# A change to a kernel

A Trainium2 kernel in raw Bass. Each change is traced through the code before it is run; then its result is given, and at the end why.

## The inputs

The reference program's inputs, by name, type and shape:

~~~text
x: float32 [64, 32, 256]
itok_B_1_198: int32 [64]
itok_B_0_6: int32 [64]
itok_Bx257_0_4111: int32 [64, 257]
itok_B_37_3939: int32 [64]
itok_B_0_3: int32 [64]
L0_cond_weights: float32 [200, 32, 32]
L0_ffn_W1: float32 [1024, 256]
L0_ffn_W2: float32 [256, 1024]
L0_ffn_W3: float32 [1024, 256]
L1_cond_W: float32 [256, 256]
L1_cond_A: float32 [8, 16, 256]
L1_cond_Bm: float32 [8, 256, 16]
L1_cond_scalings: float32 [8]
L1_ffn_gate: float32 [256, 32]
L1_ffn_gate_up_proj: float32 [32, 256, 192]
L1_ffn_down_proj: float32 [32, 96, 256]
L2_cond_Wq: float32 [256, 256]
L2_cond_Wk: float32 [128, 256]
L2_cond_Wv: float32 [128, 256]
L2_cond_Wo: float32 [256, 256]
L2_cond_q_norm_scale: float32 [32]
L2_cond_k_norm_scale: float32 [32]
L2_cond_k_blocks: float32 [4112, 4, 16, 32]
L2_cond_v_blocks: float32 [4112, 4, 16, 32]
L2_ffn_Wr: float32 [256, 1]
L2_ffn_br: float32 [1]
L2_ffn_W1: float32 [256, 1024]
L2_ffn_b1: float32 [1024]
L2_ffn_W2: float32 [1024, 256]
L2_ffn_b2: float32 [256]
L3_cond_W_base: float32 [256, 256]
L3_cond_Wt: float32 [256, 256]
L3_cond_A: float32 [4, 16, 256]
L3_cond_B_w: float32 [4, 256, 16]
L3_cond_Wp: float32 [256, 256]
L3_cond_scaling: float32 [4]
L3_ffn_gate_w: float32 [8, 256]
L3_ffn_w1: float32 [8, 352, 256]
L3_ffn_w2: float32 [8, 256, 176]
L3_ffn_shared_gate_up_w: float32 [1408, 256]
L3_ffn_shared_down_w: float32 [256, 704]
L3_ffn_shared_gate_w: float32 [1, 256]
~~~

## The kernel

This version passes the check below. Parts that the changes do not touch are left out, as marked.

~~~python
from contextlib import ExitStack
import numpy as np
import concourse.bass as bass
from concourse import mybir
ALU = mybir.AluOpType
ACT = mybir.ActivationFunctionType
F32 = mybir.dt.float32
BF16 = mybir.dt.bfloat16
FR = mybir.dt.float32r
I32 = mybir.dt.int32
X = mybir.AxisListType.X
P = 128
B, S, D = 64, 32, 256
T = B * S
KD = D // P
NT = T // P
CH = 512
NCH = T // CH
TPC = CH // P
BPT, BPC = P // S, CH // S
H0 = 1024
E1, K1, F1 = 32, 4, 96
E3, K3, F3, FS = 8, 2, 176, 704
R = 16
G, GS, HD = 4, 2, 32
BLOCK, WINDOW, NBLK, NROWS = 16, 128, 257, 4112
WB = WINDOW // BLOCK + S // BLOCK + 1
WK = WB * BLOCK
NEWB = S // BLOCK + 1
SEGS = NEWB * B
WG = 8
WGR = WG * WB
ROW = BLOCK * 2 * G * HD
KW = G * HD
SEL = 4
H2 = 1024
EPS = 1e-6
FAR = float(2 ** 17)
MASKED = -1e30
def pieces(total):
    return [min(P, total - a) for a in range(0, total, P)]
class Moe:
    def __init__(self, experts, chosen, shared, rank, total, step0, chunk0, acc0, piece0, split_down, high0):
        self.E, self.K, self.Z = experts, chosen, rank
        self.EW = experts + shared
        self.RW = self.EW + self.EW % 2
        self.shared = shared
        self.total = total
        self.widths = pieces(total)
        self.M = len(self.widths)
        self.step0, self.chunk0, self.acc0, self.piece0 = step0, chunk0, acc0, piece0
        self.split_down, self.high0 = split_down, high0
        self.links = 18 if shared else 16
M0 = H0 // P
SLOTS = 3
# ... lines 56 to 59 left out
TAIL_LINKS = 17
O_CREDIT = 16
MAGIC = 1.5 * 2 ** 23
TWO_PI_HI = 6.28125
TWO_PI_LO = float(2 * np.pi - 6.28125)
def constants():
# ... lines 66 to 72 left out
    seg_j, seg_b = np.repeat(np.arange(NEWB), B), np.tile(np.arange(B), NEWB)
    c = np.arange(WK)
    sel_t, sel_b = np.repeat(np.arange(TPC), BPT * SEL), np.tile(np.repeat(np.arange(BPT), SEL), TPC)
    def rows(x):
        return np.broadcast_to(np.asarray(x, np.float32).reshape(1, -1), (P, np.size(x)))
    late = {
# ... lines 79 to 87 left out
        "rank": rows(np.tile(np.arange(SEL), TPC * BPT)),
# ... lines 89 to 103 left out
    def sels(L, owner):
        x = np.zeros((P, L.M * P), np.float32)
        for j in range(3):
            x[j * L.EW + owner, np.arange(L.total)] = 1
        return x
# ... lines 109 to 115 left out
    def pack(d):
        at, out, o = {}, [], 0
        for name, x in d.items():
            x = np.asarray(x, np.float32).reshape(P, -1)
            at[name] = (o, x.shape[1])
            o += x.shape[1]
            out.append(x)
        return at, np.ascontiguousarray(np.concatenate(out, axis=1))
    return pack(late), pack(first), pack(cast)
class Chain:
    def __init__(self, eng, sem, base=0):
        self.eng, self.sem, self.base, self.n = eng, sem, base, 0
    def link(self, ins):
        self.n += 1
        ins.then_inc(self.sem, 1)
        self.eng.wait_ge(self.sem, self.base + self.n)
def build(nc, a):
    (late_at, _), (first_at, _), (cast_at, _) = constants()
    with ExitStack() as ctx:
        base = {}
        def sb(name, shape, dt=F32):
            base[name] = -(-nc.sbuf_base // 32) * 32
            return ctx.enter_context(nc.sbuf_tensor(name, shape, dt))
        def rounded(name, host, word, shape):
            assert word % 8 == 0
            return nc.alloc_sbuf_tensor_at(name, [P] + shape, FR, offset=base[host] + 4 * word).ap()
        def sem(name):
            return ctx.enter_context(nc.semaphore(name))
        ps = ctx.enter_context(nc.psum_tensor("ps", [P, 8, 512], F32))
        newblk = nc.dram_tensor("newblk", (SEGS, ROW), F32).ap()
        tab_d = nc.dram_tensor("tab_d", (B, WB), F32).ap()
        dest_d = nc.dram_tensor("dest_d", (B, NEWB * BLOCK), F32).ap()
        tok_d = nc.dram_tensor("tok_d", (B, S), I32).ap()
# ... lines 149 to 151 left out
        big = sb("big", [P, 2 * KD * N3 + L3.M * D])
        l1_gate = big[:, 0:KD * N1].rearrange("p (k n) -> p k n", k=KD)
        l1_up = big[:, KD * N1:2 * KD * N1].rearrange("p (k n) -> p k n", k=KD)
        l3_gate = big[:, 0:KD * N3].rearrange("p (k n) -> p k n", k=KD)
        l3_up = big[:, KD * N3:2 * KD * N3].rearrange("p (k n) -> p k n", k=KD)
        l3_down = big[:, 2 * KD * N3:].rearrange("p (m n) -> p m n", n=D)
        stage = big[:, 0:2 * ROW].rearrange("p (j n) -> p j n", j=2)
        rest = big[:, 2 * ROW:]
        early = sb("early", [P, 12288])
# ... lines 161 to 182 left out
        F = {n: mid[:, 3072 + o:3072 + o + w] for n, (o, w) in first_at.items()}
# ... lines 184 to 186 left out
        wqkv = mid[:, 0:1024].rearrange("p (k n) -> p k n", k=KD)
# ... lines 188 to 195 left out
        l1_gateh, l1_gatel = rounded("l1_gateh", "early", 0, [KD, N1]), rounded("l1_gatel", "big", 0, [KD, N1])
        l1_uph = [rounded("l1_uph0", "yT", 0, [N1]), rounded("l1_uph1", "mid", 0, [N1])]
        l1_upl = rounded("l1_upl", "big", KD * N1, [KD, N1])
        l3_gateh, l3_gatel = rounded("l3_gateh", "early", 0, [KD, N3]), rounded("l3_gatel", "big", 0, [KD, N3])
        l3_uph, l3_upl = rounded("l3_uph", "early", KD * N3, [KD, N3]), rounded("l3_upl", "big", KD * N3, [KD, N3])
        l3_down2 = [rounded("l3_downh", "mid", 0, [L3.M, D]), rounded("l3_downl", "big", 2 * KD * N3, [L3.M, D])]
        late = sb("late", [P, sum(w for _, w in late_at.values())])
        C = {n: late[:, o:o + w] for n, (o, w) in late_at.items()}
# ... lines 204 to 218 left out
        work = sb("work", [P, 2560])
        silu = work[:, 0:1536].rearrange("p (s n) -> p s n", s=SLOTS)
        hid = [work[:, 1536:2048], work[:, 2048:2560], mid[:, 4096:4608]]
        hidh = [rounded("hidh0", "work", 1536, [CH]), rounded("hidh1", "work", 2048, [CH]),
                rounded("hidh2", "mid", 4096, [CH])]
        hidh3 = hidh[0:2] + [rounded("hidh3", "yT", 1024, [CH])]
        hidl = rounded("hidl", "mid", 4608, [SLOTS, CH])
        prod = work[:, 2048:2560]
        wdiag = work[:, 0:2048].rearrange("p (i n) -> p i n", n=P)
        raw3 = work[:, 0:1280].rearrange("p (k n) -> p k n", k=KD)
        ycur = sb("ycur", [P, KD, CH])
        yhigh = rounded("yhigh", "ycur", 0, [KD, CH])
        ylow1 = rounded("ylow1", "mid", 3072, [KD, CH])
        ylow3 = rounded("ylow3", "yT", 0, [KD, CH])
        routerh = sb("routerh", [P, KD * L1.EW], FR)
        routerl = sb("routerl", [P, KD * L1.EW], FR)
# ... lines 235 to 247 left out
        awt = sb("awt", [P, KD, 64])
        wpb = sb("wpb", [64, D])
# ... lines 250 to 279 left out
        names = ("late cast x xrows cond w0 w2 small1 big1 down1 ints first small2 small2b l2w raw3 big3 sel3 kvt "
# ... lines 281 to 283 left out
                 "chain1 chain3 chain2 prep amask tabst tabld destst destld tokst tokld seggot segst rowps "
                 "rowsb trig angles fold folds foldg xs_ready qkv_ready squared ssq_ready root_ready v_ready "
                 "normed gained rot_ready roped qps_ready qsb_ready scattered ropesteps qklinks "
                 "curidx curidx2 gold0 gold1 gnew0 gnew1 shuf0 shuf1 kt_ps kt_sb qbd_ready s_ps nb_ready p_ready rr_ready pn_ready "
                 "pt_ps pt_sb o_ps o_sb qzero ytok_ps ytok_sb ldiag_ready lrow_ps lex_ready lexe_ready "
                 "pick_ready fx_ps fx_sb pwt_ps pwt_sb h_ps h_sb outl_ps outl_sb fin_ready fint_ps fint_sb s_out "
                 "stdlinks mlinks qkv_end passed ylow_ready hfull_ready hhigh_ready w0h w0l downh1 w1h w1l w3h w3l wqkv gu_done routed3 rowused masked keys").split()
        s = {n: sem(n) for n in names}
        def split_matmul(out, weights, rows, start, stop):
            (wh, wl), (xh, xl) = weights, rows
            for n, (w, x) in enumerate(((wh, xh), (wh, xl), (wl, xh))):
                last = nc.tensor.matmul(out, w, x, start=start and n == 0,
                                        stop=stop and n == 2)
            return last
        def pe_gate_up(m, w, gate, up, ylow=ylow1):
            cols = slice(m * P, m * P + w)
            for bank, weights in ((m % 2, gate), (2 + m % 2, up)):
                for k in range(KD):
                    last = split_matmul(ps[0:w, bank, :], [x[:, cols] for x in weights[k]],
                                        (yhigh[:, k, :], ylow[:, k, :]), k == 0, k == KD - 1)
            last.then_inc(s["gu_ready"], 1)
        def pe_down(pe, m, w, down, split, step, last_m, high=hidh):
            pe.wait_ge(s["hid_ready"], step + m + 1)
            for d in range(KD):
                cols = slice(d * P, (d + 1) * P)
                if not split:
                    last = nc.tensor.matmul(ps[:, 6 + d, :], down[0:w, m, cols], hid[m % SLOTS][0:w, :],
                                            start=(m == 0), stop=(m == last_m))
                else:
                    last = split_matmul(ps[:, 6 + d, :], [x[0:w, m, cols] for x in down],
                                        (high[m % SLOTS][0:w, :], hidl[0:w, m % SLOTS, :]), m == 0, m == last_m)
            if m == last_m:
                last.then_inc(s["acc_ready"], 1)
        def act_high(act, m, w, step, high=hidh):
            act.wait_ge(s["hfull_ready"], step + m + 1)
            nc.scalar.activation(high[m % SLOTS][0:w, :], silu[0:w, m % SLOTS, :], ACT.Copy)\
                .then_inc(s["hhigh_ready"], 1)
        def dve_low(dve, m, w, step, high=hidh):
            dve.wait_ge(s["hhigh_ready"], step + m + 1)
            nc.vector.tensor_tensor(hidl[0:w, m % SLOTS, :], silu[0:w, m % SLOTS, :], high[m % SLOTS][0:w, :],
                                    ALU.subtract).then_inc(s["hid_ready"], 1)
        def act_silu(act, m, w, step):
            act.wait_ge(s["gu_ready"], step + m + 1)
            nc.scalar.activation(silu[0:w, m % SLOTS, :], ps[0:w, m % 2, :], ACT.Silu).then_inc(s["silu_ready"], 1)
        def dve_residual(dve, tc, acc0):
            dve.wait_ge(s["acc_ready"], tc + acc0 + 1)
            for d in range(KD):
                cols = xT[:, d, bass.ds(tc * CH, CH)]
                last = nc.vector.tensor_tensor(cols, ps[:, 6 + d, :], cols, ALU.add)
            last.then_inc(s["acc_used"], 1)
# ... lines 334 to 356 left out
            def spread(m):
                w = L.widths[m]
                nc.tensor.matmul(ps[0:w, 4 + m % 2, :], selb[0:3 * L.EW, m * P:m * P + w], partsT[0:3 * L.EW, :],
                                 start=True, stop=True).then_inc(s["w_ready"], 1)
# ... lines 361 to 385 left out
        def moe_act(act, L, tc):
            step, n = tc * L.M + L.step0, tc + L.chunk0
            act.wait_ge(s["y_ready"], n + 1)
            for d in range(KD):
                last = nc.scalar.activation(yhigh[:, d, :], ps[:, 2 + d, :], ACT.Copy)
            last.then_inc(s["ycur_ready"], 1)
            act.wait_ge(s["shifted"], n + 1)
            last = nc.scalar.activation(rt[1][:, 0:TPC * L.E], rt[0][:, 0:TPC * L.E], ACT.Exp)
            if L.shared:
                last = nc.scalar.activation(rcol[:, 3, :], rcol[:, 4, :], ACT.Exp, scale=-1.0)
            last.then_inc(s["exp_ready"], 1)
            act_silu(act, 0, L.widths[0], step)
            act_silu(act, 1, L.widths[1], step)
            act.wait_ge(s["partsT_ready"], n + 1)
            nc.scalar.activation(partsT[0:3 * L.EW, :], ps[:, 5, :].bitcast(BF16)[0:3 * L.EW, 0:CH],
                                 ACT.Copy).then_inc(s["partsT_used"], 1)
            for m in range(2, L.M):
                if L.split_down:
                    for h in range(0 if m == 2 else m - 1, m):
                        act_high(act, h, L.widths[h], tc * L.M + L.high0, hidh3)
                act_silu(act, m, L.widths[m], step)
            if L.split_down:
                act_high(act, L.M - 1, L.widths[-1], tc * L.M + L.high0, hidh3)
        def moe_dve(dve, L, li, tc, chain_sem):
# ... lines 410 to 422 left out
            E, EW = L.E, L.EW
            flat = TPC * E
            def tiles(x, e=E):
                return x[:, 0:TPC * e].rearrange("p (t e) -> p t e", t=TPC)
            def over(col, e=E):
                return col.broadcast_to([P, TPC, e])
# ... lines 429 to 431 left out
            nc.vector.sem_inc(s["passed"], 1)
# ... lines 433 to 474 left out
                    nc.vector.tensor_tensor(row, row, ps[0:w, 4 + m % 2, :], ALU.mult).then_inc(s["hfull_ready"], 1)
# ... lines 476 to 480 left out
        SC = 1.0 / 16.0
        block = ctx.enter_context(nc.Block())
        TURNED = 16 * 2 * BPT
        @block.sync
        def _(sp):
            nc.sync.sem_inc(s["shuf1"], TURNED)
# ... lines 487 to 510 left out
            sp.dma_start(rest[0:B, 4402:4450], dest_d).then_inc(s["destld"], 16)
            sp.wait_ge(s["tokst"], 1)
            sp.dma_start(tok_d, rest[0:B, 4450:4482].bitcast(I32)).then_inc(s["tokld"], 16)
            sp.wait_ge(s["tokld"], 16)
            with nc.allow_non_contiguous_dma(reason="2048 words"):
                sp.dma_start(tok_i[:, :], tok_d.rearrange("(i b) t -> (b t) i", b=BPT)).then_inc(s["tokld"], 16)
            sp.wait_ge(s["seggot"], 32)
            sp.dma_start(newblk[0:P, :], stage[:, 0, :]).then_inc(s["segst"], 16)
            sp.dma_start(newblk[P:SEGS, :], stage[0:B, 1, :]).then_inc(s["segst"], 16)
            sp.wait_ge(s["segst"], 32)
            sp.wait_ge(s["tokst"], 1)
            sp.dma_start(l1_gate, a["gate1"]).then_inc(s["big1"], 16)
            sp.dma_start(l1_up, a["up1"]).then_inc(s["big1"], 16)
            sp.wait_ge(s["acc_used"], NCH)
            sp.dma_start(l1_down, a["down1"]).then_inc(s["down1"], 16)
            sp.wait_ge(s["acc_used"], 2 * NCH)
            sp.dma_start(mid[:, 0:1024], a["l2w"][:, 0:1024]).then_inc(s["wqkv"], 16)
            k0 = first_at["key"][0]
            assert first_at["keyless"][0] == k0 + WK
            sp.dma_start(zm[:, 0:2 * WK], a["first"][:, k0:k0 + 2 * WK]).then_inc(s["keys"], 16)
            sp.dma_start(mid[:, 1024:5632], a["l2w"][:, 1024:5632]).then_inc(s["l2w"], 16)
            sp.dma_start(big[:, 0:2 * KD * N3], a["gu3"]).then_inc(s["big3"], 16)
            sp.wait_ge(s["masked"], 1)
            with sp.Fori(0, NCH) as tc:
                for t in range(TPC):
                    slot = t % 2
                    sp.wait_ge(s["gnew0" if slot == 0 else "gnew1"], (tc * 2 + t // 2 + 1) * 16)
                    nc.sync.sem_inc(s["passed"], 1)
                    sp.wait_ge(s["o_ps"], tc * BPC + (O_CREDIT - BPC + BPT * (t + 1)))
                    for q in range(BPT):
                        for h, (i0, i1) in enumerate(((0, 6), (6, WB))):
                            sp.dma_start(kv2[t][0:(i1 - i0) * BLOCK, h, q, :],
                                         kvw[slot * 64 + q * WB + i0:slot * 64 + q * WB + i1, :, :])\
                                .then_inc(s["shuf0" if slot == 0 else "shuf1"], 16)
            sp.wait_ge(s["acc_used"], 3 * NCH)
            sp.dma_start(raw3, a["raw3"]).then_inc(s["raw3"], 16)
            sp.dma_start(l3_down, a["down3"]).then_inc(s["big3"], 16)
            with sp.Fori(0, NCH) as tc:
                sp.wait_ge(s["acc_used"], tc + 3 * NCH + 1)
                sp.dma_start(a["out"][:, :, bass.ds(tc * CH, CH)], xT[:, :, bass.ds(tc * CH, CH)])\
                    .then_inc(s["s_out"], 16)
            sp.wait_ge(s["s_out"], 16 * NCH)
        @block.gpsimd
        def _(pool):
            def gather(out, src, idx, signal, **kw):
                nc.gpsimd.indirect_dma_start(
                    out=out, out_offset=None, in_=src, in_offset=bass.IndirectOffsetOnAxis(ap=idx, axis=0), **kw
                ).then_inc(signal, 16)
            nc.gpsimd.memset(work[:, 0:2048], 0.0).then_inc(s["wzero"], 1)
            pool.wait_ge(s["condx"], 1)
            for i in range(NT):
                gather(wrows[:, i, :], a["cond_w"], cond_x[:, i:i + 1], s["wrows"])
            o1, o2 = cast_at["identb"][0], cast_at["sel1"][0]
            pool.dma_start(identb[:, :], a["cast"][:, o1:o1 + P]).then_inc(s["castb"], 16)
            pool.dma_start(tselb[:, :, :], a["cast"][:, o1 + P:o2].rearrange("p (q n) -> p q n", q=BPT))\
                .then_inc(s["castb"], 16)
            pool.dma_start(selb[:, :], a["cast"][:, o2:o2 + L1.M * P]).then_inc(s["castb"], 16)
            pool.wait_ge(s["condidx"], 1)
            gather(stage[:, 0, :], a["cache"], seg_i[:, 0:1], s["seggot"])
            gather(stage[0:B, 1, :], a["cache"], seg_i[0:B, 1:2], s["seggot"])
            pool.wait_ge(s["segst"], 32)
            pool.wait_ge(s["tokld"], 32)
            for c in range(NCH):
                pool.wait_ge(s["roped"], c + 1)
                pool.wait_ge(s["v_ready"], c + 1)
                for t in range(TPC):
                    i = c * TPC + t
# ... lines 578 to 580 left out
                    ).then_inc(s["scattered"], 16)
                pool.wait_ge(s["scattered"], (c + 1) * (16 * TPC))
            pool.wait_ge(s["scattered"], 16 * NT)
            pool.wait_ge(s["qkv_end"], 1)
            nc.gpsimd.memset(Qbd, 0.0).then_inc(s["qzero"], 1)
            pool.wait_ge(s["qzero"], 1)
            o3 = cast_at["sel3"][0]
            pool.dma_start(selb[:, 0:L3.M * P], a["cast"][:, o3:o3 + L3.M * P]).then_inc(s["sel3"], 16)
            def old_blocks(t):
                slot = t % 2
                gather(early[slot * 64:slot * 64 + BPT * WB, 0:ROW], a["cache"], cur_i[0:BPT * WB, 4 + t:5 + t],
                       s["gold0" if slot == 0 else "gold1"])
            def new_blocks(tc, t):
                slot = t % 2
                pool.wait_ge(s["gold0" if slot == 0 else "gold1"], (tc * 2 + t // 2 + 1) * 16)
                nc.gpsimd.sem_inc(s["passed"], 1)
                gather(early[slot * 64:slot * 64 + BPT * WB, 0:ROW], newblk, cur_i[0:BPT * WB, 8 + t:9 + t],
                       s["gnew0" if slot == 0 else "gnew1"], bounds_check=SEGS - 1, oob_is_err=False)
            with pool.Fori(0, NCH) as tc:
                nc.gpsimd.tensor_copy(cur_i[0:BPT * WB, 4:8], win_i[:, bass.ds(tc * TPC, TPC)])
                nc.gpsimd.tensor_copy(cur_i[0:BPT * WB, 8:12], new_i[:, bass.ds(tc * TPC, TPC)])\
                    .then_inc(s["curidx2"], 1)
                pool.wait_ge(s["curidx2"], tc + 1)
                nc.gpsimd.sem_inc(s["passed"], 1)
                for t in range(TPC):
                    if t >= 1:
                        new_blocks(tc, t - 1)
                        pool.wait_ge(s["shuf0" if t % 2 == 0 else "shuf1"],
                                     (tc * 2 + t // 2) * TURNED + (TURNED if t % 2 else 0))
                        nc.gpsimd.sem_inc(s["passed"], 1)
                    old_blocks(t)
                new_blocks(tc, TPC - 1)
                pool.wait_ge(s["shuf0"], (tc * 2 + 2) * TURNED)
                pool.wait_ge(s["gnew1"], (tc * 2 + 2) * 16)
                nc.gpsimd.sem_inc(s["passed"], 1)
        @block.scalar
        def _(act):
            act.wait_ge(s["folds"], 1)
            nc.scalar.activation(sinb[:], sinb[:], ACT.Sin)
            nc.scalar.activation(cosb[:], cosb[:], ACT.Sin).then_inc(s["trig"], 1)
            for g in range(0, 8, 2):
                act.wait_ge(s["y0"], g + 1)
# ... lines 623 to 625 left out
            act.wait_ge(s["w0"], 16)
            nc.scalar.activation(l0_high, early[:, 0:4096], ACT.Copy).then_inc(s["w0h"], 1)
            act.wait_ge(s["had"], 1)
            nc.scalar.activation(l0_down2[0], ps[:, 0:4, :].rearrange("p c (m n) -> p (c m) n", n=D), ACT.Copy).then_inc(s["down0"], 1)
            with act.Fori(0, NCH) as tc:
                act.wait_ge(s["gu_done"], tc + 1)
                nc.scalar.activation(yhigh, yT[:, :, bass.ds(tc * CH, CH)], ACT.Copy).then_inc(s["ycur_ready"], 1)
                for m in range(M0 + 1):
                    if m >= 1:
                        act_high(act, m - 1, P, tc * M0)
                    if m < M0:
                        act_silu(act, m, P, tc * M0)
            act.wait_ge(s["acc_used"], NCH)
            act.wait_ge(s["big1"], 32)
            act.wait_ge(s["tokst"], 1)
            for k in range(KD):
                nc.scalar.activation(l1_gateh[:, k, :], l1_gate[:, k, :], ACT.Copy).then_inc(s["w1h"], 1)
                nc.scalar.activation(l1_uph[k], l1_up[:, k, :], ACT.Copy).then_inc(s["w1h"], 1)
            with act.Fori(0, NCH) as tc:
                moe_act(act, L1, tc)
            def rows_in(c):
                nc.scalar.activation(ycur[:, :, :], xT[:, :, c * CH:(c + 1) * CH], ACT.Copy).then_inc(s["xs_ready"], 1)
            def queries_out(c):
                act.wait_ge(s["qps_ready"], c + 1)
                nc.scalar.activation(qT[:, :, c * CH:(c + 1) * CH], ps[:, 4:6, :], ACT.Copy)\
                    .then_inc(s["qsb_ready"], 1)
            act.wait_ge(s["acc_used"], 2 * NCH)
            rows_in(0)
            for c in range(NCH):
# ... lines 655 to 657 left out
                if c >= 2:
                    act.wait_ge(s["scattered"], (c - 1) * (16 * TPC))
                nc.scalar.activation(kvrow[c % 2][:, :, KW:2 * KW], ps[:, 0:4, 384:512], ACT.Copy)\
                    .then_inc(s["v_ready"], 1)
                if c + 1 < NCH:
                    rows_in(c + 1)
                if c >= 1:
                    queries_out(c - 1)
                act.wait_ge(s["ssq_ready"], c + 1)
                nc.scalar.activation(kcol[:, 0, :], kcol[:, 1, :], ACT.Sqrt).then_inc(s["root_ready"], 1)
            queries_out(NCH - 1)
            act.wait_ge(s["qsb_ready"], NCH)
            nc.scalar.activation(rcol[:, 3, :], rcol[:, 1, :], ACT.Copy).then_inc(s["qkv_end"], 1)
            act.wait_ge(s["masked"], 1)
            def keys_out(tc, n):
                act.wait_ge(s["kt_ps"], tc * BPC + (n + 1))
                nc.scalar.activation(KTs[:, n % 2, :], ps[:, n % 2, 0:WK], ACT.Copy).then_inc(s["kt_sb"], 1)
            def exponentials(tc, n):
                act.wait_ge(s["nb_ready"], tc * BPC + (n + 1))
                for h in range(2):
                    last = nc.scalar.activation(Pex[:, n % 2, h, :], ps[:, 2 + n % 2, h * WK:(h + 1) * WK], ACT.Exp,
                                                bias=acol[:, 1, n % 2, h:h + 1], scale=SC,
                                                accum_out=acol[:, 2, n % 2, h:h + 1])
                last.then_inc(s["p_ready"], 1)
            def probs_out(tc, n):
                act.wait_ge(s["pt_ps"], tc * BPC + (n + 1))
                nc.scalar.activation(PTs[0:96, n % 2, 0, :], ps[0:96, 4 + n % 2, 0:256], ACT.Copy)
                nc.scalar.activation(PTs[0:80, n % 2, 1, :], ps[0:80, 4 + n % 2, 256:512], ACT.Copy)\
                    .then_inc(s["pt_sb"], 1)
            with act.Fori(0, NCH) as tc:
# ... lines 688 to 702 left out
                act.wait_ge(s["pwt_ps"], tc + 1)
                nc.scalar.activation(pwT[0:64, :], ps[0:64, 4, :], ACT.Copy).then_inc(s["pwt_sb"], 1)
                act.wait_ge(s["h_ps"], tc + 1)
                for m in range(H2 // P):
                    last = nc.scalar.activation(hT2[:, m, :], ps[:, 5, m * 64:(m + 1) * 64], ACT.Gelu,
                                                bias=b21[:, m:m + 1])
                last.then_inc(s["h_sb"], 1)
                act.wait_ge(s["outl_ps"], tc + 1)
                nc.scalar.activation(outl[0:64, :], ps[0:64, 0, 0:256], ACT.Copy).then_inc(s["outl_sb"], 1)
            act.wait_ge(s["fin_ready"], 1)
            nc.scalar.activation(awt[:, :, :], ps[:, 0, 0:128].rearrange("p (k n) -> p k n", k=KD), ACT.Copy)
            nc.scalar.activation(wpb[:, :], ps[0:64, 1, 0:256], ACT.Copy).then_inc(s["fint_sb"], 1)
            act.wait_ge(s["acc_used"], 3 * NCH)
            act.wait_ge(s["big3"], 16)
            for k in range(KD):
                nc.scalar.activation(l3_gateh[:, k, :], l3_gate[:, k, :], ACT.Copy).then_inc(s["w3h"], 1)
                nc.scalar.activation(l3_uph[:, k, :], l3_up[:, k, :], ACT.Copy).then_inc(s["w3h"], 1)
            act.wait_ge(s["big3"], 32)
            nc.scalar.activation(l3_down2[0], l3_down, ACT.Copy).then_inc(s["w3h"], 1)
            with act.Fori(0, NCH) as tc:
                moe_act(act, L3, tc)
        @block.vector
        def _(dve):
            ch = Chain(dve, s["chain1"])
# ... lines 727 to 785 left out
            nc.vector.sem_inc(s["rowused"], 1)
# ... lines 787 to 798 left out
            def over_o(x):
                return x.unsqueeze(1).broadcast_to([P, BLOCK, B])
# ... lines 801 to 833 left out
            nc.vector.tensor_tensor(l0_low, early[:, 0:4096], l0_high, ALU.subtract).then_inc(s["w0l"], 1)
# ... lines 835 to 838 left out
            WR = BPT * WB
# ... lines 840 to 854 left out
            ch.link(nc.vector.tensor_reduce(eqt[0:B, 0:S], toks, X, ALU.add))
            nc.vector.tensor_copy(rest[0:B, 4450:4482].bitcast(I32), eqt[0:B, 0:S]).then_inc(s["tokst"], 1)
            dve.wait_ge(s["small1"], 80)
            ch.link(nc.vector.tensor_copy(adapt_f, adapt_i))
# ... lines 859 to 862 left out
            with dve.Fori(0, NCH) as tc:
                dve.wait_ge(s["ycur_ready"], tc + 1)
                nc.vector.tensor_tensor(ylow1, yT[:, :, bass.ds(tc * CH, CH)], yhigh, ALU.subtract).then_inc(s["ylow_ready"], 1)
                for m in range(M0):
                    dve.wait_ge(s["silu_ready"], tc * M0 + (m + 1))
                    nc.vector.tensor_tensor(silu[:, m % SLOTS, :], silu[:, m % SLOTS, :], ps[:, 2 + m % 2, :], ALU.mult)\
                        .then_inc(s["hfull_ready"], 1)
                    dve_low(dve, m, P, tc * M0)
                dve_residual(dve, tc, 0)
            router = small1[:, :, D + P:]
            high, low = (x[:, 0:KD * E1].rearrange("p (k e) -> p k e", k=KD) for x in (routerh, routerl))
            ch.link(nc.vector.tensor_copy(high, router))
            nc.vector.tensor_tensor(low, router, high, ALU.subtract).then_inc(s["w1l"], 1)
            for k in range(KD):
                dve.wait_ge(s["w1h"], 2 * k + 1)
                nc.vector.tensor_tensor(l1_gatel[:, k, :], l1_gate[:, k, :], l1_gateh[:, k, :],
                                        ALU.subtract).then_inc(s["w1l"], 1)
                dve.wait_ge(s["w1h"], 2 * k + 2)
                nc.vector.tensor_tensor(l1_upl[:, k, :], l1_up[:, k, :], l1_uph[k],
                                        ALU.subtract).then_inc(s["w1l"], 1)
            with dve.Fori(0, NCH) as tc:
                moe_dve(dve, L1, 0, tc, s["stdlinks"])
                dve_residual(dve, tc, L1.acc0)
            dve.wait_ge(s["trig"], 1)
            dve.wait_ge(s["small2"], 80)
            nc.vector.tensor_scalar(gain[:, :], gain[:, :], 1.0, None, ALU.add).then_inc(s["gained"], 1)
            dve.wait_ge(s["gained"], 1)
            NH = G * GS + G
# ... lines 891 to 908 left out
                def trig(table):
                    return table[:, c * TPC:(c + 1) * TPC, :].unsqueeze(2).broadcast_to([P, TPC, NH, HD // 2])
                def temp(x):
                    return x.rearrange("p (t h d) -> p t h d", t=TPC, d=HD // 2)
# ... lines 913 to 934 left out
            def per_tile(x):
                return x[:, 0:NT].unsqueeze(2).broadcast_to([P, NT, WK])
            def per_key(x):
                return x.unsqueeze(1).broadcast_to([P, NT, WK])
# ... lines 939 to 947 left out
            def block_diagonals(tc, n):
                if n >= 4:
                    dve.wait_ge(s["s_ps"], tc * BPC + (n - 2))
                q = Qbd[:, (n // 2) % 2, :, :].rearrange("p b (g h t) -> p b g h t", g=G, h=GS)
                for g in range(G):
                    rows = slice(g * HD, (g + 1) * HD)
                    src = qT[rows, :, bass.ds(tc * CH + n * S, 2 * S)].rearrange("p h (b t) -> p b h t", b=2)
                    last = nc.vector.tensor_copy(q[rows, :, g, :, :], src)
                last.then_inc(s["qbd_ready"], 2)
            def normalise(tc, n):
                dve.wait_ge(s["rr_ready"], tc * BPC + (n + 1))
                for h in range(2):
                    last = nc.vector.tensor_scalar(Pn[:, n % 2, h, :], Pex[:, n % 2, h, :],
                                                   acol[:, 3, n % 2, h:h + 1], None, ALU.mult)
                last.then_inc(s["pn_ready"], 1)
            def maxima(tc, n):
                dve.wait_ge(s["s_ps"], tc * BPC + (n + 1))
                nc.vector.tensor_reduce(acol[:, 0, n % 2, :],
                                        ps[:, 2 + n % 2, 0:2 * WK].rearrange("p (h c) -> p h c", h=2), X, ALU.max)\
                    .then_inc(s["mlinks"], 1)
                dve.wait_ge(s["mlinks"], tc * BPC + (n + 1))
                nc.vector.tensor_scalar(acol[:, 1, n % 2, :], acol[:, 0, n % 2, :], -SC, None, ALU.mult)\
                    .then_inc(s["nb_ready"], 1)
            def sums(tc, n):
                dve.wait_ge(s["p_ready"], tc * BPC + (n + 1))
                nc.vector.reciprocal(acol[:, 3, n % 2, :], acol[:, 2, n % 2, :]).then_inc(s["rr_ready"], 1)
            def values_out(tc, n):
                dve.wait_ge(s["o_ps"], tc * BPC + (O_CREDIT + n + 1))
                nc.vector.tensor_copy(oT[:, :, n * S:(n + 1) * S],
                                      ps[:, 6 + n % 2, 0:GS * S].rearrange("p (h t) -> p h t", h=GS))\
                    .then_inc(s["o_sb"], 1)
            dve.wait_ge(s["qzero"], 1)
            with dve.Fori(0, NCH) as tc:
# ... lines 981 to 996 left out
                def r3(x):
                    return x[:, 0:P].rearrange("p (t e) -> p t e", t=TPC)
                def const(x):
                    return x.unsqueeze(1).broadcast_to([P, TPC, S])
                def over(x, n=S):
                    return x.unsqueeze(2).broadcast_to([P, TPC, n])
# ... lines 1003 to 1005 left out
                nc.vector.sem_inc(s["passed"], 1)
# ... lines 1007 to 1017 left out
                ch.link(nc.vector.tensor_tensor(r3(rt[4]), r3(rt[3]), const(C["before"]), ALU.mult))
                ch.link(nc.vector.tensor_tensor(r3(rt[3]), r3(rt[4]), r3(rt[2]), ALU.add))
                ch.link(nc.vector.tensor_reduce(lcol[:, 3, :], r3(rt[3]), X, ALU.add))
                NP = TPC * BPT * SEL
# ... lines 1022 to 1034 left out
                dve_residual(dve, tc, 2 * NCH)
            router = small3[:, :, D:]
            high, low = (x[:, 0:KD * L3.RW].rearrange("p (k e) -> p k e", k=KD) for x in (routerh, routerl))
            nc.vector.tensor_copy(high, router).then_inc(s["routed3"], 1)
            dve.wait_ge(s["routed3"], 1)
            nc.vector.tensor_tensor(low, router, high, ALU.subtract).then_inc(s["w3l"], 1)
            split = [x for k in range(KD) for x in ((l3_gatel[:, k, :], l3_gate[:, k, :], l3_gateh[:, k, :]),
                                                    (l3_upl[:, k, :], l3_up[:, k, :], l3_uph[:, k, :]))]
            for i, (low, full, high) in enumerate(split + [(l3_down2[1], l3_down, l3_down2[0])]):
                dve.wait_ge(s["w3h"], i + 1)
                nc.vector.tensor_tensor(low, full, high, ALU.subtract).then_inc(s["w3l"], 1)
            with dve.Fori(0, NCH) as tc:
                moe_dve(dve, L3, 1, tc, s["chain3"])
                dve_residual(dve, tc, L3.acc0)
        @block.tensor
        def _(pe):
            nc.tensor.sem_inc(s["o_ps"], O_CREDIT)
            pe.wait_ge(s["rowps"], 1)
            nc.tensor.matmul(ps[:, 7, 0:256], C["ones"][0:B, :], diag4[0:B, :, :], start=True, stop=True)\
                .then_inc(s["rowsb"], 1)
            pe.wait_ge(s["rowused"], 1)
            pe.wait_ge(s["xrows"], 16)
            pe.wait_ge(s["wdiag"], 1)
# ... lines 1058 to 1070 left out
            nc.tensor.sem_inc(s["gu_done"], 1)
# ... lines 1072 to 1078 left out
                        nc.tensor.sem_inc(s["gu_done"], 1)
# ... lines 1080 to 1088 left out
            with pe.Fori(0, NCH) as tc:
                moe_pe(pe, L1, tc, small1[:, :, 0:D], small1[:, :, D:D + P], b1s,
                       [(l1_gateh[:, k, :], l1_gatel[:, k, :]) for k in range(KD)],
                       [(l1_uph[k], l1_upl[:, k, :]) for k in range(KD)], l1_down)
            pe.wait_ge(s["wqkv"], 16)
            def projections(c):
                pe.wait_ge(s["xs_ready"], c + 1)
                if c >= 1:
                    pe.wait_ge(s["qklinks"], (c - 1) * 6 + 3)
                for t in range(TPC):
                    for k in range(KD):
                        last = nc.tensor.matmul(ps[:, t, :], ycur[:, k, t * P:(t + 1) * P], wqkv[:, k, :],
                                                start=(k == 0), stop=(k == KD - 1))
                last.then_inc(s["qkv_ready"], 1)
            def queries(c):
                pe.wait_ge(s["roped"], c + 1)
                for t in range(TPC):
                    for h in range(GS):
                        last = nc.tensor.transpose(
                            ps[:, 4 + h, t * P:(t + 1) * P],
                            qkn[c % 2].rearrange("p (t n) -> p t n", t=TPC)[:, t, h * P:(h + 1) * P], ident)
                last.then_inc(s["qps_ready"], 1)
            projections(0)
            for c in range(NCH):
                if c + 1 < NCH:
                    projections(c + 1)
                queries(c)
            pe.wait_ge(s["qsb_ready"], NCH)
            pe.wait_ge(s["l2w"], 16)
            pe.wait_ge(s["masked"], 1)
            def keys(tc, n):
                t, q = n // BPT, n % BPT
                if q == 0:
                    pe.wait_ge(s["shuf0" if t % 2 == 0 else "shuf1"], (tc * 2 + t // 2 + 1) * TURNED + (TURNED if t % 2 else 0))
                nc.tensor.transpose(ps[:, n % 2, 0:96], kv2[t][0:96, 0, q, 0:KW], ident[0:96, 0:96])
                nc.tensor.transpose(ps[:, n % 2, 96:WK], kv2[t][0:80, 1, q, 0:KW], ident[0:80, 0:80])\
                    .then_inc(s["kt_ps"], 1)
            def scores(tc, n):
                pe.wait_ge(s["kt_sb"], tc * BPC + (n + 1))
                pe.wait_ge(s["qbd_ready"], tc * BPC + (n + 1))
                for h in range(2):
                    out = ps[:, 2 + n % 2, h * WK:(h + 1) * WK]
                    nc.tensor.matmul(out, Qbd[:, (n // 2) % 2, n % 2, h * P:(h + 1) * P], KTs[:, n % 2, :], start=True, stop=False)
                    last = nc.tensor.matmul(out, tselb[:, n % BPT, :],
                                            maskb[:, bass.ds(tc * (TPC * WK) + (n // BPT) * WK, WK)],
                                            start=False, stop=True)
                last.then_inc(s["s_ps"], 1)
            def probs(tc, n):
                pe.wait_ge(s["pn_ready"], tc * BPC + (n + 1))
                bank = ps[:, 4 + n % 2, :]
                for h in range(2):
                    nc.tensor.transpose(bank[0:96, h * P:(h + 1) * P], Pn[:, n % 2, h, 0:96], ident)
                for h in range(2):
                    last = nc.tensor.transpose(bank[0:80, 256 + h * P:256 + (h + 1) * P], Pn[:, n % 2, h, 96:WK],
                                               ident)
                last.then_inc(s["pt_ps"], 1)
            def values(tc, n):
                t, q = n // BPT, n % BPT
                pe.wait_ge(s["pt_sb"], tc * BPC + (n + 1))
                if n >= 2:
                    pe.wait_ge(s["o_sb"], tc * BPC + (n - 1))
                for g in range(G):
                    for h, r in ((0, 96), (1, 80)):
                        last = nc.tensor.matmul(ps[g * HD:(g + 1) * HD, 6 + n % 2, 0:GS * S],
                                                kv2[t][0:r, h, q, KW + g * HD:KW + (g + 1) * HD],
                                                PTs[0:r, n % 2, h, g * GS * S:(g + 1) * GS * S],
                                                start=(h == 0), stop=(h == 1))
                last.then_inc(s["o_ps"], 1)
            with pe.Fori(0, NCH) as tc:
# ... lines 1158 to 1181 left out
                NP = TPC * BPT * SEL
# ... lines 1183 to 1202 left out
                pe.wait_ge(s["pwt_sb"], tc + 1)
                for d in range(KD):
                    last = nc.tensor.matmul(ps[:, 6 + d, :], outl[0:NP, d * P:(d + 1) * P], pwT[0:NP, :],
                                            start=False, stop=True)
                last.then_inc(s["acc_ready"], 1)
                pe.wait_ge(s["acc_used"], tc + 2 * NCH + 1)
            pe.wait_ge(s["raw3"], 16)
            aT, wt, bn, wpT = raw3[:, :, 0:64], raw3[:, :, 64:320], raw3[:, :, 320:384], raw3[:, :, 384:640]
            for i in range(KD):
                for k in range(KD):
                    nc.tensor.matmul(ps[:, 0, i * 64:(i + 1) * 64], wt[:, k, i * P:(i + 1) * P], aT[:, k, :],
                                     start=(k == 0), stop=(k == KD - 1))
            for k in range(KD):
                last = nc.tensor.matmul(ps[0:64, 1, 0:D], bn[:, k, :], wpT[:, k, :], start=(k == 0),
                                        stop=(k == KD - 1))
            last.then_inc(s["fin_ready"], 1)
            pe.wait_ge(s["fint_sb"], 1)
            pe.wait_ge(s["w3l"], 2 + 2 * KD)
            pe.wait_ge(s["sel3"], 16)
            with pe.Fori(0, NCH) as tc:
                moe_pe(pe, L3, tc, small3[:, :, 0:D], awt, wpb,
                       [(l3_gateh[:, k, :], l3_gatel[:, k, :]) for k in range(KD)],
                       [(l3_uph[:, k, :], l3_upl[:, k, :]) for k in range(KD)], l3_down2)
def kernel(**inputs):
# ... lines 1227 to 1231 left out
    def fold(w):
        return w.reshape(KD, P, -1).transpose(1, 0, 2)
    def tokens(x):
        return _np.repeat(x, S).reshape(NT, P).T
# ... lines 1236 to 1242 left out
    down3 = _np.concatenate([v["L3_ffn_w2"].transpose(0, 2, 1).reshape(E3 * F3, D), v["L3_ffn_shared_down_w"].T,
                             _np.zeros((L3.M * P - N3, D), _np.float32)])
    scal1 = _np.repeat(v["L1_cond_scalings"], R)
    scal3 = _np.tile(_np.repeat(v["L3_cond_scaling"], R), 2)
# ... lines 1247 to 1249 left out
    arrays = {
        "cond": tokens(v["itok_B_1_198"]),
        "kv": _np.concatenate([tokens(kvlen), _np.tile(kvlen, 2)[:, None]], axis=1),
# ... lines 1253 to 1285 left out
    arrays["gain"] = _np.broadcast_to(_np.concatenate([_np.tile(arrays.pop("gq"), G * GS),
                                                       _np.tile(arrays.pop("gk"), G)])[None], (P, 384))
    nc = _bacc.Bacc("TRN2", target_bir_lowering=False, num_devices=1)
    sent, a = {}, {}
    for name, x in arrays.items():
        x = _np.ascontiguousarray(x)
        sent[f"in_{name}"] = x
        a[name] = nc.dram_tensor(f"in_{name}", x.shape, _mybir.dt.from_np(x.dtype), kind="ExternalInput").ap()
    a["out"] = nc.dram_tensor("out_x", (P, KD, T), _mybir.dt.float32, kind="ExternalOutput").ap()
# ... lines 1295 to 1299 left out
~~~

## The check

Each version is built for the chip and then run in the instruction-level simulator with its race detector on. The run must end, and the outputs must be finite and agree with the reference within bounds. A version can fail by a data race, a semaphore race, a deadlock, NaN or inf, wrong values, a read of memory that it has not written, or a refusal by the build. The simulator fills memory that was never written with NaN and refuses most reads of bytes that still belong to an earlier tile.

## Change 1, to the kernel above

~~~diff
--- before.py
+++ after.py
@@ -225,7 +225,7 @@
         hidl = rounded("hidl", "mid", 4608, [SLOTS, CH])
         prod = work[:, 2048:2560]
         wdiag = work[:, 0:2048].rearrange("p (i n) -> p i n", n=P)
-        raw3 = work[:, 0:1280].rearrange("p (k n) -> p k n", k=KD)
+        raw3 = early[:, ROW:ROW + 1280].rearrange("p (k n) -> p k n", k=KD)
         ycur = sb("ycur", [P, KD, CH])
         yhigh = rounded("yhigh", "ycur", 0, [KD, CH])
         ylow1 = rounded("ylow1", "mid", 3072, [KD, CH])
@@ -287,7 +287,7 @@
                  "curidx curidx2 gold0 gold1 gnew0 gnew1 shuf0 shuf1 kt_ps kt_sb qbd_ready s_ps nb_ready p_ready rr_ready pn_ready "
                  "pt_ps pt_sb o_ps o_sb qzero ytok_ps ytok_sb ldiag_ready lrow_ps lex_ready lexe_ready "
                  "pick_ready fx_ps fx_sb pwt_ps pwt_sb h_ps h_sb outl_ps outl_sb fin_ready fint_ps fint_sb s_out "
-                 "stdlinks mlinks qkv_end passed ylow_ready hfull_ready hhigh_ready w0h w0l downh1 w1h w1l w3h w3l wqkv gu_done routed3 rowused masked keys").split()
+                 "stdlinks mlinks qkv_end passed ylow_ready hfull_ready hhigh_ready w0h w0l downh1 w1h w1l w3h w3l wqkv gu_done routed3 rowused masked keys poolhigh down3").split()
         s = {n: sem(n) for n in names}
         def split_matmul(out, weights, rows, start, stop):
             (wh, wl), (xh, xl) = weights, rows
@@ -525,6 +525,7 @@
             sp.dma_start(l1_down, a["down1"]).then_inc(s["down1"], 16)
             sp.wait_ge(s["acc_used"], 2 * NCH)
             sp.dma_start(mid[:, 0:1024], a["l2w"][:, 0:1024]).then_inc(s["wqkv"], 16)
+            sp.dma_start(raw3, a["raw3"]).then_inc(s["raw3"], 16)
             k0 = first_at["key"][0]
             assert first_at["keyless"][0] == k0 + WK
             sp.dma_start(zm[:, 0:2 * WK], a["first"][:, k0:k0 + 2 * WK]).then_inc(s["keys"], 16)
@@ -542,9 +543,8 @@
                             sp.dma_start(kv2[t][0:(i1 - i0) * BLOCK, h, q, :],
                                          kvw[slot * 64 + q * WB + i0:slot * 64 + q * WB + i1, :, :])\
                                 .then_inc(s["shuf0" if slot == 0 else "shuf1"], 16)
-            sp.wait_ge(s["acc_used"], 3 * NCH)
-            sp.dma_start(raw3, a["raw3"]).then_inc(s["raw3"], 16)
-            sp.dma_start(l3_down, a["down3"]).then_inc(s["big3"], 16)
+            sp.wait_ge(s["o_ps"], O_CREDIT + B)
+            sp.dma_start(l3_down, a["down3"]).then_inc(s["down3"], 16)
             with sp.Fori(0, NCH) as tc:
                 sp.wait_ge(s["acc_used"], tc + 3 * NCH + 1)
                 sp.dma_start(a["out"][:, :, bass.ds(tc * CH, CH)], xT[:, :, bass.ds(tc * CH, CH)])\
@@ -568,6 +568,11 @@
             pool.wait_ge(s["condidx"], 1)
             gather(stage[:, 0, :], a["cache"], seg_i[:, 0:1], s["seggot"])
             gather(stage[0:B, 1, :], a["cache"], seg_i[0:B, 1:2], s["seggot"])
+            pool.wait_ge(s["big1"], 32)
+            pool.wait_ge(s["tokst"], 1)
+            nc.gpsimd.tensor_copy(l1_uph[1], l1_up[:, 1, :]).then_inc(s["poolhigh"], 1)
+            pool.wait_ge(s["poolhigh"], 1)
+            nc.gpsimd.tensor_tensor(l1_upl[:, 1, :], l1_up[:, 1, :], l1_uph[1], ALU.subtract).then_inc(s["w1l"], 1)
             pool.wait_ge(s["segst"], 32)
             pool.wait_ge(s["tokld"], 32)
             for c in range(NCH):
@@ -613,6 +618,16 @@
                 pool.wait_ge(s["shuf0"], (tc * 2 + 2) * TURNED)
                 pool.wait_ge(s["gnew1"], (tc * 2 + 2) * 16)
                 nc.gpsimd.sem_inc(s["passed"], 1)
+            pool.wait_ge(s["big3"], 16)
+            pool.wait_ge(s["shuf1"], (2 * NCH + 1) * TURNED)
+            pool.wait_ge(s["shuf0"], 2 * NCH * TURNED)
+            for i, (low, full, high) in enumerate(((l3_gatel[:, 0, :], l3_gate[:, 0, :], l3_gateh[:, 0, :]),
+                                                   (l3_gatel[:, 1, :], l3_gate[:, 1, :], l3_gateh[:, 1, :]),
+                                                   (l3_upl[:, 0, :], l3_up[:, 0, :], l3_uph[:, 0, :]))):
+                pool.wait_ge(s["o_ps"], O_CREDIT + B - BPC + BPT * (2 if i == 2 else 1))
+                nc.gpsimd.tensor_copy(high, full).then_inc(s["poolhigh"], 1)
+                pool.wait_ge(s["poolhigh"], i + 2)
+                nc.gpsimd.tensor_tensor(low, full, high, ALU.subtract).then_inc(s["w3l"], 1)
         @block.scalar
         def _(act):
             act.wait_ge(s["folds"], 1)
@@ -638,9 +653,9 @@
             act.wait_ge(s["acc_used"], NCH)
             act.wait_ge(s["big1"], 32)
             act.wait_ge(s["tokst"], 1)
-            for k in range(KD):
-                nc.scalar.activation(l1_gateh[:, k, :], l1_gate[:, k, :], ACT.Copy).then_inc(s["w1h"], 1)
-                nc.scalar.activation(l1_uph[k], l1_up[:, k, :], ACT.Copy).then_inc(s["w1h"], 1)
+            nc.scalar.activation(l1_gateh[:, 0, :], l1_gate[:, 0, :], ACT.Copy).then_inc(s["w1h"], 1)
+            nc.scalar.activation(l1_uph[0], l1_up[:, 0, :], ACT.Copy).then_inc(s["w1h"], 1)
+            nc.scalar.activation(l1_gateh[:, 1, :], l1_gate[:, 1, :], ACT.Copy).then_inc(s["w1h"], 1)
             with act.Fori(0, NCH) as tc:
                 moe_act(act, L1, tc)
             def rows_in(c):
@@ -661,6 +676,10 @@
                     .then_inc(s["v_ready"], 1)
                 if c + 1 < NCH:
                     rows_in(c + 1)
+                if c == 0:
+                    act.wait_ge(s["fin_ready"], 1)
+                    nc.scalar.activation(awt[:, :, :], ps[:, 6, 0:128].rearrange("p (k n) -> p k n", k=KD), ACT.Copy)
+                    nc.scalar.activation(wpb[:, :], ps[0:64, 7, 0:256], ACT.Copy).then_inc(s["fint_sb"], 1)
                 if c >= 1:
                     queries_out(c - 1)
                 act.wait_ge(s["ssq_ready"], c + 1)
@@ -709,15 +728,9 @@
                 last.then_inc(s["h_sb"], 1)
                 act.wait_ge(s["outl_ps"], tc + 1)
                 nc.scalar.activation(outl[0:64, :], ps[0:64, 0, 0:256], ACT.Copy).then_inc(s["outl_sb"], 1)
-            act.wait_ge(s["fin_ready"], 1)
-            nc.scalar.activation(awt[:, :, :], ps[:, 0, 0:128].rearrange("p (k n) -> p k n", k=KD), ACT.Copy)
-            nc.scalar.activation(wpb[:, :], ps[0:64, 1, 0:256], ACT.Copy).then_inc(s["fint_sb"], 1)
             act.wait_ge(s["acc_used"], 3 * NCH)
-            act.wait_ge(s["big3"], 16)
-            for k in range(KD):
-                nc.scalar.activation(l3_gateh[:, k, :], l3_gate[:, k, :], ACT.Copy).then_inc(s["w3h"], 1)
-                nc.scalar.activation(l3_uph[:, k, :], l3_up[:, k, :], ACT.Copy).then_inc(s["w3h"], 1)
-            act.wait_ge(s["big3"], 32)
+            nc.scalar.activation(l3_uph[:, 1, :], l3_up[:, 1, :], ACT.Copy).then_inc(s["w3h"], 1)
+            act.wait_ge(s["down3"], 16)
             nc.scalar.activation(l3_down2[0], l3_down, ACT.Copy).then_inc(s["w3h"], 1)
             with act.Fori(0, NCH) as tc:
                 moe_act(act, L3, tc)
@@ -873,13 +886,11 @@
             high, low = (x[:, 0:KD * E1].rearrange("p (k e) -> p k e", k=KD) for x in (routerh, routerl))
             ch.link(nc.vector.tensor_copy(high, router))
             nc.vector.tensor_tensor(low, router, high, ALU.subtract).then_inc(s["w1l"], 1)
-            for k in range(KD):
-                dve.wait_ge(s["w1h"], 2 * k + 1)
-                nc.vector.tensor_tensor(l1_gatel[:, k, :], l1_gate[:, k, :], l1_gateh[:, k, :],
-                                        ALU.subtract).then_inc(s["w1l"], 1)
-                dve.wait_ge(s["w1h"], 2 * k + 2)
-                nc.vector.tensor_tensor(l1_upl[:, k, :], l1_up[:, k, :], l1_uph[k],
-                                        ALU.subtract).then_inc(s["w1l"], 1)
+            for i, (low, full, high) in enumerate(((l1_gatel[:, 0, :], l1_gate[:, 0, :], l1_gateh[:, 0, :]),
+                                                   (l1_upl[:, 0, :], l1_up[:, 0, :], l1_uph[0]),
+                                                   (l1_gatel[:, 1, :], l1_gate[:, 1, :], l1_gateh[:, 1, :]))):
+                dve.wait_ge(s["w1h"], i + 1)
+                nc.vector.tensor_tensor(low, full, high, ALU.subtract).then_inc(s["w1l"], 1)
             with dve.Fori(0, NCH) as tc:
                 moe_dve(dve, L1, 0, tc, s["stdlinks"])
                 dve_residual(dve, tc, L1.acc0)
@@ -1038,9 +1049,8 @@
             nc.vector.tensor_copy(high, router).then_inc(s["routed3"], 1)
             dve.wait_ge(s["routed3"], 1)
             nc.vector.tensor_tensor(low, router, high, ALU.subtract).then_inc(s["w3l"], 1)
-            split = [x for k in range(KD) for x in ((l3_gatel[:, k, :], l3_gate[:, k, :], l3_gateh[:, k, :]),
-                                                    (l3_upl[:, k, :], l3_up[:, k, :], l3_uph[:, k, :]))]
-            for i, (low, full, high) in enumerate(split + [(l3_down2[1], l3_down, l3_down2[0])]):
+            for i, (low, full, high) in enumerate(((l3_upl[:, 1, :], l3_up[:, 1, :], l3_uph[:, 1, :]),
+                                                   (l3_down2[1], l3_down, l3_down2[0]))):
                 dve.wait_ge(s["w3h"], i + 1)
                 nc.vector.tensor_tensor(low, full, high, ALU.subtract).then_inc(s["w3l"], 1)
             with dve.Fori(0, NCH) as tc:
@@ -1109,11 +1119,22 @@
                             qkn[c % 2].rearrange("p (t n) -> p t n", t=TPC)[:, t, h * P:(h + 1) * P], ident)
                 last.then_inc(s["qps_ready"], 1)
             projections(0)
+            pe.wait_ge(s["raw3"], 16)
+            aT, wt, bn, wpT = raw3[:, :, 0:64], raw3[:, :, 64:320], raw3[:, :, 320:384], raw3[:, :, 384:640]
+            for i in range(KD):
+                for k in range(KD):
+                    nc.tensor.matmul(ps[:, 6, i * 64:(i + 1) * 64], wt[:, k, i * P:(i + 1) * P], aT[:, k, :],
+                                     start=(k == 0), stop=(k == KD - 1))
+            for k in range(KD):
+                last = nc.tensor.matmul(ps[0:64, 7, 0:D], bn[:, k, :], wpT[:, k, :], start=(k == 0),
+                                        stop=(k == KD - 1))
+            last.then_inc(s["fin_ready"], 1)
             for c in range(NCH):
                 if c + 1 < NCH:
                     projections(c + 1)
                 queries(c)
             pe.wait_ge(s["qsb_ready"], NCH)
+            pe.wait_ge(s["fint_sb"], 1)
             pe.wait_ge(s["l2w"], 16)
             pe.wait_ge(s["masked"], 1)
             def keys(tc, n):
@@ -1206,17 +1227,6 @@
                                             start=False, stop=True)
                 last.then_inc(s["acc_ready"], 1)
                 pe.wait_ge(s["acc_used"], tc + 2 * NCH + 1)
-            pe.wait_ge(s["raw3"], 16)
-            aT, wt, bn, wpT = raw3[:, :, 0:64], raw3[:, :, 64:320], raw3[:, :, 320:384], raw3[:, :, 384:640]
-            for i in range(KD):
-                for k in range(KD):
-                    nc.tensor.matmul(ps[:, 0, i * 64:(i + 1) * 64], wt[:, k, i * P:(i + 1) * P], aT[:, k, :],
-                                     start=(k == 0), stop=(k == KD - 1))
-            for k in range(KD):
-                last = nc.tensor.matmul(ps[0:64, 1, 0:D], bn[:, k, :], wpT[:, k, :], start=(k == 0),
-                                        stop=(k == KD - 1))
-            last.then_inc(s["fin_ready"], 1)
-            pe.wait_ge(s["fint_sb"], 1)
             pe.wait_ge(s["w3l"], 2 + 2 * KD)
             pe.wait_ge(s["sel3"], 16)
             with pe.Fori(0, NCH) as tc:
~~~

### Trace

1. The hunks, in order.
 - `raw3` moves from `work[:, 0:1280]` to `early[:, ROW:ROW + 1280]`, words 4096..5376.
 - Semaphores `poolhigh` and `down3` are added.
 - SP loads `raw3` after `acc_used` 2*NCH. `l3_down` now waits `o_ps` ≥ O_CREDIT+B and signals `down3`.
 - Pool computes `l1_uph[1]` and `l1_upl[:, 1]`, and after its loop the L3 gate halves and up half 0.
 - ACT loses those copies. The awt/wpb copies move to c == 0, reading banks 6 and 7. The waits on `big3` 16 and 32 are removed and `down3` 16 is added.
 - DVE loses the matching subtractions.
 - PE runs the raw3 products after `projections(0)` in banks 6 and 7, and waits `fint_sb` before attention.

2. Counts. `w1l` had 1 + 2*KD = 5 increments. It now has 1 + 3 from DVE and 1 from Pool, which is 5. `w3l` had 1 + 4 + 1 = 6. It now has 3 from Pool and 1 + 2 from DVE, which is 6, and PE waits `2 + 2 * KD` = 6, so two producers meet only a full-total wait. The wait on `w1l` is left out. `w1h` is now 3, with DVE waits 1, 2, 3. `w3h` is now 2, with DVE waits 1, 2. `poolhigh` reaches 1 in L1, then the waits `i + 2` are 2, 3, 4. These close.

3. Pool's L1 part. `l1_uph[1]` is mid 0..3072. ACT used to write it after `acc_used` NCH, while Pool waits only `big1` 32 and `tokst` 1. Could layer 0 still use mid 0..3072? The printed layer 0 users are `ylow1` at 3072..4096 and `hidl` at 4608..6144, both above it. `hid[2]`/`hidh2` at 4096 is above it too. The place of `l0_down2` and the adapt tables is left out. `big1` comes after SP's waits on `segst` and `tokst`, and Pool issued the gathers behind `seggot` earlier, so no cycle forms. The subtraction waits `poolhigh` 1, as the Trainium skill's GPSIMD page asks only where another core wrote the partitions; here it is waited anyway. All operands are SBUF, so the rule that GpSimd cannot reach PSUM is kept.

4. raw3 in early 4096..5376. `l1_gateh` covers 0..6144, and its last PE reads precede `acc_used` 2*NCH, on which SP waits before the DMA. PE waits `raw3` 16. Who writes the region next? `kv2` lies in an unprinted place, but its shuffles follow the gathers. Those follow Pool's `qkv_end`, which ACT sends after `fin_ready`. Whether `qkn` or `kvrow` overlaps is left out.

5. Banks 6 and 7. DVE's last layer 1 residual read ends with `acc_used` 2*NCH. PE reaches the products after `xs_ready` 1, which follows that wait in ACT. Projections use banks 0..3 and queries 4, 5. In bank 6 each pair of k products finishes before the next `start`, so a cleared bit harms no open group. ACT copies them out and sends `fint_sb`, and PE waits for it before `keys`. At c = 0 ACT has done `rows_in(1)` before it waits `fin_ready`, and PE sends `fin_ready` before `projections(1)`, so there is no deadlock. `awt` and `wpb` are buffers of their own.

6. `down3`. `o_ps` ends at 16 + 4*16 = 80 = O_CREDIT + B, so the wait is met after the last `values`. The target is big 8448..12800. Which attention buffers lie there, and whether the tail (`oT`, `hT2`, `outl`) does, is left out.

7. Pool's L3 part. `shuf1` ends at TURNED + 8*TURNED = 9*TURNED, which equals `(2 * NCH + 1) * TURNED`. `shuf0` ends at 8*TURNED. So every read of early 0..4096 by the shuffles is over. `l3_gateh` covers 0..4224 and waits `o_ps` 68, meaning tile 0 of the last chunk is done. `l3_uph[:, 0]` covers 4224..6336 and waits 72, meaning tiles 0 and 1 are done. Each `kv2[t]` holds 2*4*256 = 2048 words. If `kv2[2]` started at 6144, 6144..6336 would be written while `values` for n = 8..11 may read it. The definition is left out, so this remains a possibility only.

8. The removed waits. The writer of `l3_up` is `sp.dma_start(big[:, 0:2 * KD * N3], a["gu3"]).then_inc(s["big3"], 16)`. Pool waits `big3` 16 before its reads. ACT now runs:
 `act.wait_ge(s["acc_used"], 3 * NCH)`
 `nc.scalar.activation(l3_uph[:, 1, :], l3_up[:, 1, :], ACT.Copy)`
 and the wait on `big3` 16 that stood between them is gone. Does `acc_used` 12 carry the completion of gu3? SP never waits `big3`. It waits `masked`, which shows nothing of gu3 in the printed lines. The chain to `acc_used` goes through the shuffles, PE, ACT and DVE. The shuffles are later DMAs of the same SP queue, but each reads only 6 or 5 partitions and so runs on fewer SDMA engines than gu3, and the Trainium skill's DMA page says completion is not FIFO per issuing engine, so their semaphores do not show that all of gu3 has landed.

9. Could Pool carry it? Its `big3` wait comes after its loop, and the increments behind it are `poolhigh` and `w3l`. ACT waits neither before this copy. `down3` is waited after the copy, and SP's wait before that DMA is on `o_ps`. DVE reads and overwrites `l3_up[:, 1, :]` after `w3h` 1 only, which inherits the same gap. In the printed lines nothing orders the gu3 write of big words 4224 + 2112 to 8448 before the ACT read.

10. In time, gu3 is issued before all of attention and will long have landed, so the values would probably be right and only the detector would object. A hidden wait on `big3`, or a detector that treats one DMA queue as ordered, would clear it. In the printed code the waits on `big3` belonged to ACT alone.

11. Ranking. The missing `big3` wait before ACT's copy of `l3_up[:, 1, :]` is the firmest fault, present on every schedule as an unordered pair. The possible `kv2[2]` overlap would be met earlier and is of the same kind. Counts, bank use and progress close. The forecast is a data race, tempered by the unprinted layouts and the unseen waits.

Verdict before the run: it fails with a data race (chance of passing: 38 in 100).

### Result

The version failed with a data race.

~~~text
RaceCondition: Single-core race (core 0)
READ(big) without proper synchronization with prior op WRITE(big) that updates big3 to 16, but this READ only waited on big3 >= 0. The prior op is SDMA packets on HWDGE queue of SP (qSPDynamicHW) engines 0,1,2,3,4,5,6,7,8,9,10,11,12,13,14,15 (#36 on engine 0).
Prior Instruction I-123 :  SP DMACopy out=[dt.float32@big_set:[[12800, 128], [1, 8448]]] in=[dt.float32@in_gu3_set:[[8448, 128], [1, 8448]]] queue=qSPDynamicHW mode=Copy oob_is_err=True cce_op=AluOpType.bypass single_packet=False ant_dge_precooked=True  update:S[big3]+=16
Current Instruction I-884 : ACT Activation wait:S[acc_used]>=12 out=[dt.float32r@l3_uph_60_set+2112:[[4224, 128], [1, 2112]]] in=[dt.float32@big_set+6336:[[12800, 128], [1, 2112]], 0, 1, 0] func=ActivationFunctionType.Copy  update:S[w3h]++1
~~~

## Trying a fix

Steps 8 and 9 found it. I-123 is SP's `gu3` load with `big3` += 16. I-884 is ACT's copy of `l3_up[:, 1, :]` from word 6336, which waits `acc_used` 12 and shows `big3` >= 0. A repair must restore ACT's own wait on `big3` 16.

~~~diff
--- before.py
+++ after.py
@@ -730,4 +730,5 @@
                 nc.scalar.activation(outl[0:64, :], ps[0:64, 0, 0:256], ACT.Copy).then_inc(s["outl_sb"], 1)
             act.wait_ge(s["acc_used"], 3 * NCH)
+            act.wait_ge(s["big3"], 16)
             nc.scalar.activation(l3_uph[:, 1, :], l3_up[:, 1, :], ACT.Copy).then_inc(s["w3h"], 1)
             act.wait_ge(s["down3"], 16)
~~~

The wait counts the full 16 of the `gu3` load, the only producer left on `big3`, so ACT's read is ordered after it. DVE's subtraction inherits the order through `w3h` 1. SP issues the load long before, so no cycle forms, and no count changes. The remaining risk is a second fault in layer 3 that the first hid, such as an overlap in the left-out layouts. Most of the moved work likely ran before I-884 without complaint. Chance of passing: 86 in 100.

The patched version passed the check.

The run confirms that the race is gone and that no second fault hid behind it in the check; the patched version was not run on a chip. The patch cures the fault and keeps the rest of the change. "A repair must restore ACT's own wait" is too strong: a wait by ACT for `poolhigh` 2, which Pool reaches only after its own wait for `big3` 16, would also carry the order.

## Why change 1 failed

The Trainium skill's DMA page decides the case: completion is not FIFO per issuing engine, and only the full increment of 16 shows that the data has landed. Before the change, ACT's wait for `big3` 16 stood in front of its four gate and up copies, and DVE inherited the order through `w3h`.

On a chip the same order is missing, so stale words are allowed. The DMA is issued before all of attention, so stale data is unlikely in practice; not run.

The trace in hindsight. The forecast was right, by the right cause; steps 8 and 9 decided it and hold.

Steps 3, 4, 6 and 7 left doubts on unprinted layouts. The patched version only adds the wait, passes and keeps all of that code, so the checker finds no race there. In particular, the possible `kv2[2]` overlap of step 7, which rested on guessed offsets, is not a fault for the checker.

To carry over. When a conversion loop is split between engines and its waits go with it, check for each copy left behind that its engine is still ordered after the DMA that fills its source. A wait on the engine that took the other copies does not cover it unless a later semaphore carries that order across, and later DMAs of the same queue that run on fewer SDMA engines do not cover it either.
